# A change to a kernel

A Trainium2 kernel in raw Bass. Each change is traced through the code before it is run; then its result is given, and at the end why.

## The inputs

The reference program's inputs, by name, type and shape:

~~~text
x: float32 [3125, 256]
src: int32 [100000]
dst: int32 [100000]
edge_weight: float32 [100000]
L0_gnn_wq: float32 [256, 256]
L0_gnn_bq: float32 [256]
L0_gnn_wk: float32 [256, 256]
L0_gnn_bk: float32 [256]
L0_gnn_wv: float32 [256, 256]
L0_gnn_bv: float32 [256]
L0_gnn_ws: float32 [256, 256]
L0_gnn_bs: float32 [256]
L0_gnn_we: float32 [1, 1]
L0_gnn_be: float32 [1]
L0_gnn_g1: float32 [256]
L0_gnn_b1: float32 [256]
L0_gnn_g2: float32 [256]
L0_gnn_b2: float32 [256]
L0_gnn_w_ff1: float32 [256, 512]
L0_gnn_b_ff1: float32 [512]
L0_gnn_w_ff2: float32 [512, 256]
L0_gnn_b_ff2: float32 [256]
L0_ffn_router_w: float32 [32, 256]
L0_ffn_router_b: float32 [32]
L0_ffn_W1: float32 [32, 256, 64]
L0_ffn_b1: float32 [32, 64]
L0_ffn_W2: float32 [32, 64, 256]
L0_ffn_b2: float32 [32, 256]
~~~

## The kernel

This version passes the check below. Parts that the changes do not touch are left out, as marked.

~~~python
import concourse.bass as bass
from concourse import mybir
from contextlib import ExitStack
F32 = mybir.dt.float32
BF16 = mybir.dt.bfloat16
I32 = mybir.dt.int32
U32 = mybir.dt.uint32
ALU = mybir.AluOpType
ACT = mybir.ActivationFunctionType
AX = mybir.AxisListType.X
N, D, E = 3125, 256, 100000
FF = 2 * D
NEXP, HID = 32, 64
EPS = 1e-5
RSQRT = float(0x5F3759DF)
NEWTON = 3
P = 128
TILE = 125
NT = N // TILE
KH = D // P
CHUNK = 128
SUB = 2
PC = 8
PP = 98
EROW = PC * CHUNK
NC = PP * PC
SPAN = SUB * CHUNK
PS = PC // SUB
NS = PP * PS
WIN = 5
NW = N // WIN
STEPS = -(-E // SPAN) + NW - 1
GROUP = 2
GC = GROUP * SUB
LOADG = 4
BODY = 2 * LOADG
NG = -(-STEPS // (BODY * GROUP)) * BODY
TURNS = NG // BODY
SLOTS = NG * GROUP
SBLK = SLOTS // P
LO = 128
ROW = NT * LO
DIST = 5
TABW = 2 * CHUNK + 3 * CHUNK // 2
BIG = 1e30
MAGIC = 12582912.0
SHIFT = 30.0
SCALE = float(D) ** -0.5
MT = (N + NEXP * (P - 1)) // P
ZROWS = MT * P // TURNS
XROW = HID + 1
W_ROW = KH * HID + D + 1
SCH = [(c, min(512, ROW - c)) for c in range(0, ROW, 512)]
TRG = [(g, min(4, NT - g)) for g in range(0, NT, 4)]
class Order:
    def __init__(self, eng, sem, per=None):
        self.eng, self.sem, self.per, self.base, self.n = eng, sem, per, 0, 0
    def begin(self, t):
        self.base, self.n = t * self.per, 0
    def end(self):
        assert self.n == self.per, (self.n, self.per)
    def __call__(self, ins, mark=None):
        ins.then_inc(self.sem, 1)
        self.n += 1
        self.eng.wait_ge(self.sem, self.base + self.n)
        if mark is not None:
            self.eng.sem_inc(mark, 1)
def gnn_moe(nc, x, src, dst, edge_weight, wq, bq, wk, bk, wv, bv, ws, bs, we, be, g1, b1, g2, b2,
            w_ff1, b_ff1, w_ff2, b_ff2, router_w, router_b, W1, eb1, W2, eb2, out):
    ctx = ExitStack()
    with ctx:
        def sb(name, shape, dt=F32):
            return ctx.enter_context(nc.sbuf_tensor(name, shape, dt))
        def sem(name):
            return ctx.enter_context(nc.semaphore(name))
        def sem2(name):
            return [sem(name + "0"), sem(name + "1")]
        edge_tab = nc.dram_tensor("edge_tab", [NC, TABW], F32)
        term_rows = nc.dram_tensor("term_rows", [3, SLOTS * SUB, CHUNK], BF16)
        dist_dram = nc.dram_tensor("dist_dram", [DIST, LO], BF16)
        last_lin = nc.dram_tensor("last_lin", [NW], U32)
        adj = nc.dram_tensor("adj", [SLOTS * WIN, ROW], F32)
        xs_dram = nc.dram_tensor("xs_dram", [MT * P, D], F32)
        ys_dram = nc.dram_tensor("ys_dram", [MT * P, D], F32)
        w_dram = nc.dram_tensor("w_dram", [NEXP * P, W_ROW], F32)
        q_dram = nc.dram_tensor("q_dram", [NT, P, KH * TILE], F32)
# ... lines 87 to 94 left out
        before = sb("before", [P, P])
# ... lines 96 to 102 left out
        rw_sb = sb("rw_sb", [P, KH, NEXP])
# ... lines 104 to 112 left out
        row = {k: v[0] for k, v in rows.items()}
        kT = sb("kT", [P, KH, NT, LO])
        V_buf = sb("V", [P, NT * D])
        V = V_buf[0:TILE, :].rearrange("p (t d) -> p t d", d=D)
        x1 = sb("x1", [TILE, NT, D])
        ARENA = 21888
        arena = sb("arena", [P, ARENA])
        at = [0]
        def view(cols, rows_=P):
            at[0] += cols
            assert at[0] <= ARENA, at[0]
            return arena[0:rows_, at[0] - cols:at[0]]
# ... lines 125 to 147 left out
        STAGES = 4
# ... lines 149 to 151 left out
        LOADW = LOADG * GC * CHUNK
# ... lines 153 to 156 left out
        Z = view(2 * ROW).rearrange("p (s c) -> p s c", s=2)
        PT = view(2 * NT * TILE).rearrange("p (s j d) -> p s j d", s=2, j=NT)
        at[0] = 0
        def two(*shape):
            n = 2
            for d in shape:
                n *= d
            v = view(n)
            if len(shape) == 1:
                return v.rearrange("p (s c) -> p s c", s=2)
            return v.rearrange("p (s a c) -> p s a c", s=2, a=shape[0])
        gT, x1T, xfT = two(FF // P, TILE), two(KH, TILE), two(KH, TILE)
        x1c, xf = two(D), two(D)
        x_all = view(NT * D, TILE).rearrange("p (t d) -> p t d", d=D)
        xf_all = x_all
        owner = view(MT * NEXP).rearrange("p (j e) -> p j e", e=NEXP)
        RT = NT * NEXP
        k_flat = kT[:, :, :, :].rearrange("p k j l -> p (k j l)")
        lg, work, hot, total, upto, fresh = (k_flat[:, i * RT:(i + 1) * RT] for i in range(6))
        by_tile = lambda ap: ap.rearrange("p (t e) -> p t e", e=NEXP)
        by_exp = lambda ap: ap.rearrange("p (e t) -> p e t", t=NT)
        ES = 8
        xs, ws_e = (V_buf[:, a:a + ES * n].rearrange("p (s c) -> p s c", s=ES) for a, n in ((0, D), (ES * D, W_ROW + 1)))
        xsT, hid, ys = (view(ES * n).rearrange("p (s c) -> p s c", s=ES) for n in (KH * P, P, D))
# ... lines 181 to 194 left out
        qs = sb("qs", [P, 2, KH, TILE])
        qT = sb("qT", [P, 2, KH, TILE])
        st = sb("st", [TILE, NT, 6])
        st2 = sb("st2", [TILE, NT, 6])
        mean = sb("mean", [TILE, NT])
        var = sb("var", [TILE, NT])
        dif = sb("dif", [TILE, NT])
        rstd = sb("rstd", [TILE, NT])
# ... lines 203 to 209 left out
        yt = sb("yt", [TILE, D])
# ... lines 211 to 220 left out
        bank = [ctx.enter_context(nc.psum_tensor(f"bank{i}", [P, 512], F32)) for i in range(8)]
        XLOADS = 5
# ... lines 223 to 226 left out
        dve_mark, pool_mark = sem("dve_mark"), sem("pool_mark")
        dve_ord, diag_set, rows_bc, dist_set = sem("dve_ord"), sem("diag_set"), sem("rows_bc"), sem("dist_set")
# ... lines 229 to 235 left out
        nodes_in = [sem(f"nodes_in{i}") for i in range(XLOADS)]
        excluded, xb_set = sem("excluded"), sem("xb_set")
# ... lines 238 to 246 left out
         x1_ready) = (sem(n) for n in (
            "gidx_set", "s_ready", "s_used", "nmax_set", "e_ready", "p_ready", "front_ord", "tr_ready", "pt_ready",
            "attn_done", "o_used", "back_ord", "x1_ready"))
        x_in = [sem(f"x_in{i}") for i in range(XLOADS)]
        n1_ord, y2_ord, x1n_set = sem("n1_ord"), sem("y2_ord"), sem("x1n_set")
        (x1c_set, x1T_ps, x1T_set, f1_ps, g_set, f2_ps, y2_used, xf_set, xfc_set, xfT_ps, xfT_set, lg_ps,
         lg_set) = (sem(n) for n in (
            "x1c_set", "x1T_ps", "x1T_set", "f1_ps", "g_set", "f2_ps", "y2_used", "xf_set", "xfc_set", "xfT_ps", "xfT_set",
            "lg_ps", "lg_set"))
        (zeros_set, xs_zeroed, w_made, hot_set, ranks_ps, own_set, pos_set, xs_stored, ones_row, oidx_set, xsT_ps, xsT_set,
         hid_ps, hid_set, o_ps, ys_set, gathered, o_set, out_done) = (sem(n) for n in (
            "zeros_set", "xs_zeroed", "w_made", "hot_set", "ranks_ps", "own_set", "pos_set", "xs_stored", "ones_row", "oidx_set",
            "xsT_ps", "xsT_set", "hid_ps", "hid_set", "o_ps", "ys_set", "gathered", "o_set", "out_done"))
        xs_in, w_in, ys_stored = ([sem(f"{n}{q}") for q in range(ES)] for n in ("xs_in", "w_in", "ys_stored"))
        o_in = [sem(f"o_in{i}") for i in range(XLOADS)]
        NWB = NW // TILE
        NCONST = 7
        x_t = x.rearrange("(t p) d -> p t d", p=TILE)
        xs_v, ys_v = (v.ap().rearrange("(j p) d -> p j d", p=P) for v in (xs_dram, ys_dram))
        out_t = out.rearrange("(t p) d -> p t d", p=TILE)
        adj_v = adj.ap().rearrange("(s d) (h l) -> (d h) s l", d=WIN, l=LO)
        q_v = q_dram.ap().rearrange("t p c -> p t c")
        edge_tab_v = edge_tab.ap().rearrange("(p k) c -> p k c", k=PC)
        def node_tile(v, t):
            return v[:, bass.ds(t, 1), :].rearrange("p t d -> p (t d)")
        KV_FIRST = 3
        def skewed(eng, front, back, pause=None):
            def pair(i):
                front(2 * i + 1, 1, i)
                back(2 * i, 0, i)
                front(2 * i + 2, 0, i + 1)
                back(2 * i + 1, 1, i)
            front(0, 0, 0)
            pair(0)
            begin = 1
            if pause:
                with eng.Fori(begin, KV_FIRST) as i:
                    pair(i)
                begin = KV_FIRST
                pause()
            with eng.Fori(begin, NT // 2) as i:
                pair(i)
            back(NT - 1, 0, NT // 2)
        def pipeline(eng, *stages, n=NT, per=2):
            most = max(lag for _, lag in stages)
            begin = -(-(most + 3) // per)
            end = n // per
            def at_time(i, r):
                for step, lag in stages:
                    c = r - lag
                    if not (isinstance(i, int) and not 0 <= per * i + c < n):
                        step(per * i + c, c % per, i + c // per)
            for t in range(per * begin):
                at_time(t // per, t % per)
            with eng.Fori(begin, end) as i:
                for r in range(per):
                    at_time(i, r)
            for t in range(per * end, n + most):
                at_time(t // per, t % per)
        def staged(norm_, front, back):
            def step(t, s, u, v):
                if not (isinstance(t, int) and t + 1 >= NT):
                    front(t + 1, 1 - s, v)
                if not (isinstance(t, int) and t + 2 >= NT):
                    norm_(t + 2, s, u + 1)
                back(t, s, u)
# ... lines 313 to 318 left out
        def each(eng, step):
            for t in range(3):
                step(t, t % 2, t // 2)
            with eng.Fori(1, NT // 2) as i:
                step(2 * i + 1, 1, i)
                step(2 * i + 2, 0, i + 1)
        def turns(eng, step):
            def turn(i):
                for j in range(BODY):
                    step(i * BODY + j, j, i)
            turn(0)
            with eng.Fori(1, TURNS - 1) as i:
                turn(i)
            turn(TURNS - 1)
        def wait_from(eng, s, value):
            if not (isinstance(value, int) and value <= 0):
                eng.wait_ge(s, value)
        def product_bank(j):
            return bank[j % 2 + 4 * (j % STAGES // 2)]
        def j_bank(first, s):
            return first + s % 2
# ... lines 340 to 360 left out
        def _(sp):
# ... lines 362 to 393 left out
            def load_rows(n, s):
                sp.dma_start(dist_rows[2:DIST, s, :], term_rows.ap().rearrange("c i e -> c (i e)")[
                    :, bass.ds(n * LOADW, LOADW)]).then_inc(rows_in[s], 16)
            sp.wait_ge(terms_stored, 16 * SUB * SBLK)
            sp.wait_ge(tabT_done, SBLK)
# ... lines 399 to 401 left out
            def put(g, j, i):
                if j == 0:
                    sp.dma_start(xs_dram.ap()[bass.ds(i * ZROWS, ZROWS), :], zeros[0:ZROWS, 0:D]).then_inc(xs_zeroed, 16)
                if j % LOADG == 2 and not (isinstance(i, int) and i == TURNS - 1):
                    sp.wait_ge(dist_done, g + 2)
                    load_rows(2 * i + j // LOADG + 2, j // LOADG)
                sp.wait_ge(sums_ready, g + 1)
                sp.dma_start(adj_v[:, bass.ds(g * GROUP, GROUP), :],
                             stage[0:TILE, j % STAGES, :, :]).then_inc(stored[j % STAGES], 16)
            turns(sp, put)
            def load_q(t, s, u):
                wait_from(sp, s_ready, len(SCH) * (t - 1))
                sp.dma_start(qT[:, s, :, :].rearrange("p k t -> p (k t)"),
                             q_v[:, bass.ds(t, 1), :].rearrange("p t c -> p (t c)")).then_inc(q_in[s], 16)
                if isinstance(t, int):
                    for dst_ap, src_ap in w_parts[2 * t:2 * t + 2]:
                        sp.dma_start(dst_ap, src_ap, allow_slow_non_contiguous=True).then_inc(w_made, 16)
# ... lines 419 to 421 left out
            sp.wait_ge(x1_ready, NT)
            for i in range(XLOADS):
                c = slice(i * NT // XLOADS, (i + 1) * NT // XLOADS)
                sp.dma_start(x_all[:, c, :], x_t[:, c, :]).then_inc(x_in[i], 16)
            sp.wait_ge(xs_stored, 16 * NT)
            def load_xs(j, s, u):
                wait_from(sp, xsT_ps, j - ES + 1)
                sp.dma_start(xs[:, s, :], node_tile(xs_v, j)).then_inc(xs_in[s], 16)
            def put_ys(j, s, u):
                sp.wait_ge(ys_set, j + 1)
                sp.dma_start(node_tile(ys_v, j), ys[:, s, :]).then_inc(ys_stored[s], 16)
            pipeline(sp, (load_xs, 0), (put_ys, 6), n=MT, per=ES)
            for i in range(XLOADS):
                c = slice(i * NT // XLOADS, (i + 1) * NT // XLOADS)
                sp.wait_ge(o_set, i + 1)
                sp.dma_start(out_t[:, c, :], x1[:, c, :]).then_inc(out_done, 16)
            sp.wait_ge(out_done, 16 * XLOADS)
        @block.gpsimd
        def _(pool):
            nc.gpsimd.memset(ident[:, :], 0.0).then_inc(pool_ord, 1)
            nc.gpsimd.memset(before[:, :], 1.0).then_inc(pool_ord, 1)
            nc.gpsimd.memset(zeros[:, :], 0.0).then_inc(zeros_set, 1)
            pool.wait_ge(pool_ord, 2)
            nc.gpsimd.affine_select(out=ident[:, :], in_=ident[:, :], compare_op=ALU.not_equal, fill=1.0, base=0,
                                    pattern=[[-1, P]], channel_multiplier=1).then_inc(consts_set, 1)
            nc.gpsimd.memset(ones[:, :], 1.0).then_inc(consts_set, 1)
            nc.gpsimd.iota(iota_c[:, :], [[1, PS], [PS, PP]], base=0, channel_multiplier=0,
                           allow_small_or_imprecise_dtypes=True).then_inc(consts_set, 1)
            nc.gpsimd.iota(iota_row[:, :], [[1, P]], base=0, channel_multiplier=0,
                           allow_small_or_imprecise_dtypes=True).then_inc(consts_set, 1)
            nc.gpsimd.iota(step_col[:, :], [[P, SBLK]], base=0, channel_multiplier=1,
                           allow_small_or_imprecise_dtypes=True).then_inc(consts_set, 1)
            nc.gpsimd.iota(win_col[:, :], [[TILE, NWB]], base=0, channel_multiplier=1,
                           allow_small_or_imprecise_dtypes=True).then_inc(consts_set, 1)
            nc.gpsimd.memset(kT[:, :, :, TILE:LO], 0.0).then_inc(consts_set, 1)
            pool.wait_ge(kv_params_in, 16 * len(first_params))
            pool.wait_ge(consts_set, NCONST)
            for k in range(KH):
                d = ws_sb[:, k, k * P:(k + 1) * P]
                nc.gpsimd.tensor_tensor(d, d, ident[:, :], ALU.add).then_inc(ws_set, 1)
            nc.gpsimd.affine_select(out=before[:, :], in_=before[:, :], compare_op=ALU.is_gt, fill=0.0, base=0,
                                    pattern=[[1, P]], channel_multiplier=-1).then_inc(ws_set, 1)
            pool.wait_ge(idx_set, 1)
            pool.wait_ge(tab_stored, 16)
            for b in range(SBLK):
                for u in range(SUB):
                    nc.gpsimd.indirect_dma_start(
                        gath[:, b, u, :], None, edge_tab.ap()[:, :],
                        bass.IndirectOffsetOnAxis(ap=cidx[:, u, b:b + 1], axis=0)).then_inc(gath_in[b], 16)
            pool.wait_ge(tabT_done, SBLK)
            pool.wait_ge(terms_stored, 16 * SUB * SBLK)
            nc.gpsimd.memset(dist_rows[0:2, :, :], 1.0).then_inc(ones_set, 1)
            pool.wait_ge(arow_set, 1)
            for q in range(STAGES):
                pool.wait_ge(stored[q], 16 * (NG // STAGES))
            def fetch(t, s, u):
                wait_from(pool, p_ready, t - 1)
                nc.gpsimd.tensor_copy(gidx[0:TILE, s:s + 1], arow[0:TILE, bass.ds(t, 1)]).then_inc(gidx_set, 1)
                pool.wait_ge(gidx_set, t + 1)
                pool.sem_inc(pool_mark, 1)
                nc.gpsimd.indirect_dma_start(
                    A_sb[0:TILE, s, :], None, adj.ap()[:, :],
                    bass.IndirectOffsetOnAxis(ap=gidx[0:TILE, s:s + 1], axis=0)).then_inc(a_in[s], 16)
            each(pool, fetch)
            def pick(t, s, u):
                pool.wait_ge(x1n_set, t + 1)
                wait_from(pool, x1T_ps, t - 1)
                pool.sem_inc(pool_mark, 1)
                nc.gpsimd.tensor_copy(x1c[0:TILE, s, :], node_tile(x1, t)).then_inc(x1c_set, 1)
            def offset(t, s, u):
                if isinstance(t, int) and t == 0:
                    for i in range(XLOADS):
                        pool.wait_ge(x_in[i], 16)
                nc.gpsimd.tensor_tensor(node_tile(x_all, t), node_tile(x_all, t), row["b2"][0:TILE, :], ALU.add).then_inc(xb_set, 1)
            pool.wait_ge(params_in, 16 * len(params))
            pipeline(pool, (pick, 0), (offset, 5))
            pool.wait_ge(xs_zeroed, 16 * TURNS)
            pool.wait_ge(pos_set, 1)
            for t in range(NT):
                nc.gpsimd.indirect_dma_start(xs_dram.ap()[:, :], bass.IndirectOffsetOnAxis(ap=pos_i[:, t:t + 1], axis=0),
                                             xf_all[:, t, :], None).then_inc(xs_stored, 16)
            pool.wait_ge(w_made, 16 * len(w_parts))
            pool.wait_ge(own_set, 1)
            def weights(j, s, u):
                wait_from(pool, o_ps, j - ES + 1)
                nc.gpsimd.tensor_copy(oidx[:, s:s + 1], own_row[:, bass.ds(j, 1)]).then_inc(oidx_set, 1)
                pool.wait_ge(oidx_set, j + 1)
                pool.sem_inc(pool_mark, 1)
                nc.gpsimd.indirect_dma_start(ws_e[:, s, 0:W_ROW], None, w_dram.ap()[:, :],
                                             bass.IndirectOffsetOnAxis(ap=oidx[:, s:s + 1], axis=0)).then_inc(w_in[s], 16)
            pipeline(pool, (weights, 0), n=MT, per=ES)
            for s in range(ES):
                pool.wait_ge(ys_stored[s], 16 * (MT // ES))
            for i in range(XLOADS):
                for t in range(i * NT // XLOADS, (i + 1) * NT // XLOADS):
                    nc.gpsimd.indirect_dma_start(xf_all[:, t, :], None, ys_dram.ap()[:, :],
                                                 bass.IndirectOffsetOnAxis(ap=pos_i[:, t:t + 1], axis=0)).then_inc(o_in[i], 16)
        @block.scalar
        def _(act):
# ... lines 521 to 526 left out
            act.wait_ge(kv_params_in, 16 * len(first_params))
            act.wait_ge(consts_set, NCONST)
            nc.scalar.mul(bqs_col[:, :], bq_col[:, :], SCALE).then_inc(q_ready, 1)
            act.wait_ge(stats_set, 1)
            def n_norm(t, s, u):
                wait_from(act, hT_ps, t - 1)
                nc.scalar.activation(h[:, s, :], node_tile(V, t), ACT.Identity, bias=nmr[:, bass.ds(t, 1)],
                                     scale=rstd[:, bass.ds(t, 1)]).then_inc(h_ready, 1)
            def n_front(t, s, u):
                act.wait_ge(hT_ps, t + 1)
                wait_from(act, vs_ps, t - 1)
                nc.scalar.copy(hT[:, s, :, :], bank[2 + s][:, 0:KH * TILE].rearrange("p (k t) -> p k t", k=KH)).then_inc(hT_ready, 1)
# ... lines 539 to 558 left out
            def turn_of_nodes(i):
                step(2 * i, 0, i, i)
                step(2 * i + 1, 1, i, i + 1)
# ... lines 562 to 572 left out
                def steps(tab):
                    return tab[:, b * SUB * P:(b + 1) * SUB * P].rearrange("p (i u) -> p i u", u=SUB)
# ... lines 575 to 577 left out
            def columns(g, j, i):
                s, q = j % 2, j % STAGES
                act.wait_ge(dist_done, g + 1)
                wait_from(act, prod_done, g - STAGES + 1)
                for k in range(GC):
                    i = g * GC + k
                    ins = nc.scalar.activation(Ys[:, q, k, :], bank[2 + s][:, k * LO:(k + 1) * LO], ACT.Relu,
                                               scale=nval_tab[:, bass.ds(i, 1)])
                ins.then_inc(y_ready, 1)
            turns(act, columns)
            def exps(t, s, b):
                c, n = SCH[b]
                ins = nc.scalar.activation(Z[0:TILE, s, c:c + n], Z[0:TILE, s, c:c + n], ACT.Exp, bias=nmax[:, s:s + 1])
                if b == len(SCH) - 1:
                    ins.then_inc(e_ready, 1)
            def weights(t, s, t_next):
                wait_from(act, attn_done, t - 1)
                for g, (j, n) in enumerate(TRG):
                    act.wait_ge(tr_ready, len(TRG) * t + g + 1)
                    nc.scalar.copy(PT[0:TILE, s, j:j + n, :], bank[4 + g % 2][0:TILE, 0:n * TILE].rearrange(
                        "p (n d) -> p n d", n=n)).then_inc(pt_ready, 1)
                    if t_next is not None and g:
                        if g == 1:
                            act.wait_ge(nmax_set, t_next + 1)
                        exps(t_next, 1 - s, g - 1)
                if t_next is not None:
                    exps(t_next, 1 - s, len(SCH) - 1)
# ... lines 605 to 614 left out
            act.wait_ge(params_in, 16 * len(params))
            def f_copy(t, s, u):
                act.wait_ge(x1T_ps, t + 1)
                wait_from(act, f1_ps, t - 1)
                nc.scalar.copy(x1T[:, s, :, :], bank[s][:, 0:KH * TILE].rearrange("p (k t) -> p k t", k=KH)).then_inc(x1T_set, 1)
            def f_gelu(t, s, u):
                act.wait_ge(f1_ps, t + 1)
                wait_from(act, f2_ps, t - 1)
                for m in range(FF // P):
                    ins = nc.scalar.activation(gT[:, s, m, :], bank[2 + s][:, m * TILE:(m + 1) * TILE], ACT.Gelu_apprx_tanh,
                                               bias=bf1_col[:, m:m + 1])
                ins.then_inc(g_set, 1)
            pipeline(act, (f_gelu, 1), (f_copy, 0))
            def r_pick(t, s, u):
                act.wait_ge(xf_set, t + 1)
                wait_from(act, xfT_ps, t - 1)
                nc.scalar.copy(xf[0:TILE, s, :], node_tile(xf_all, t)).then_inc(xfc_set, 1)
            def r_copy(t, s, u):
                act.wait_ge(xfT_ps, t + 1)
                wait_from(act, lg_ps, t - 1)
                nc.scalar.copy(xfT[:, s, :, :], bank[6 + s][:, 0:KH * TILE].rearrange("p (k t) -> p k t", k=KH)).then_inc(xfT_set, 1)
            pipeline(act, (r_pick, 0), (r_copy, 1))
            act.wait_ge(ones_row, 1)
            def e_copy(j, s, u):
                act.wait_ge(xsT_ps, j + 1)
                wait_from(act, hid_ps, j - ES + 1)
                nc.scalar.copy(xsT[:, s, :], bank[j_bank(0, s)][:, 0:KH * P]).then_inc(xsT_set, 1)
            def e_relu(j, s, u):
                act.wait_ge(hid_ps, j + 1)
                wait_from(act, o_ps, j - ES + 1)
                nc.scalar.activation(hid[0:HID, s, :], bank[j_bank(2, s)][0:HID, 0:P], ACT.Relu,
                                     bias=w2s[0:HID, s, D:D + 1]).then_inc(hid_set, 1)
            pipeline(act, (e_relu, 1), (e_copy, 0), n=MT, per=ES)
        @block.vector
        def _(dve):
            V_ = nc.vector
# ... lines 651 to 655 left out
            def rounded(ap, in_ap, mul, add):
                od(V_.tensor_scalar(ap, in_ap, mul, add, ALU.mult, ALU.add))
                od(V_.tensor_scalar_add(ap, ap, MAGIC))
                od(V_.tensor_scalar_add(ap, ap, -MAGIC))
            def statistics(st):
                od(V_.tensor_tensor(mean[:, :], st[:, :, 1], st[:, :, 4], ALU.add))
                od(V_.tensor_scalar_mul(mean[:, :], mean[:, :], 0.5))
                od(V_.tensor_tensor(dif[:, :], st[:, :, 1], st[:, :, 4], ALU.subtract))
                od(V_.tensor_tensor(var[:, :], st[:, :, 2], st[:, :, 5], ALU.add))
                od(V_.scalar_tensor_tensor(dif[:, :], dif[:, :], 0.25, dif[:, :], ALU.mult, ALU.mult))
                od(V_.tensor_scalar(var[:, :], var[:, :], 1.0 / D, EPS, ALU.mult, ALU.add))
                od(V_.tensor_tensor(var[:, :], var[:, :], dif[:, :], ALU.add))
                od(V_.tensor_single_scalar(rstd[:, :].bitcast(I32), var[:, :].bitcast(I32), 1, ALU.logical_shift_right))
                od(V_.tensor_scalar(rstd[:, :].bitcast(I32), rstd[:, :].bitcast(I32), -1.0, RSQRT, ALU.mult, ALU.add))
                for _ in range(NEWTON):
                    od(V_.tensor_tensor(dif[:, :], rstd[:, :], rstd[:, :], ALU.mult))
                    od(V_.tensor_tensor(dif[:, :], dif[:, :], var[:, :], ALU.mult))
                    od(V_.tensor_scalar(dif[:, :], dif[:, :], -0.5, 1.5, ALU.mult, ALU.add))
                    od(V_.tensor_tensor(rstd[:, :], rstd[:, :], dif[:, :], ALU.mult))
            def st_tile(t):
                return st[:, bass.ds(t, 1), :].rearrange("p t c -> p (t c)")
            def st2_tile(t):
                return st2[:, bass.ds(t, 1), :].rearrange("p t c -> p (t c)")
            def normalised(out_ap, in_ap, t):
                return V_.tensor_scalar(out_ap, in_ap, mean[:, bass.ds(t, 1)], rstd[:, bass.ds(t, 1)],
                                        ALU.subtract, ALU.mult)
            for i in range(XLOADS):
                dve.wait_ge(nodes_in[i], 16)
                with dve.Fori(i * NT // XLOADS, (i + 1) * NT // XLOADS) as t:
                    V_.bn_stats(st_tile(t), node_tile(V, t)).then_inc(dve_ord, 1)
            od.n += NT
            dve.wait_ge(dve_ord, od.n)
            statistics(st)
            V_.scalar_tensor_tensor(nmr[:, :], mean[:, :], -1.0, rstd[:, :], ALU.mult, ALU.mult).then_inc(stats_set, 1)
            dve.wait_ge(consts_set, NCONST)
            i1 = iota_row[0:1, :]
            od(V_.tensor_tensor(cmp_o[0:1, 0:P], i1, i1, ALU.mult))
# ... lines 693 to 783 left out
            def one_hot(g, s, k):
                cols = slice(k * SUB, (k + 1) * SUB)
                ins = V_.tensor_tensor(Xs[:, s, cols, :], iota_row[:, 0:TILE].unsqueeze(1).to_broadcast([P, SUB, TILE]),
                                       code_tab[:, bass.ds(g * GC + k * SUB, SUB)].unsqueeze(2).to_broadcast([P, SUB, TILE]),
                                       ALU.is_equal)
                if k == GROUP - 1:
                    ins.then_inc(x_ready, 1)
# ... lines 791 to 817 left out
            def exclude(t, s, u):
                dve.wait_ge(a_in[s], 16 * (u + 1))
                wait_from(dve, tr_ready, len(TRG) * (t - 1))
                V_.tensor_scalar(Z[0:TILE, s, :], A_sb[0:TILE, s, :], 0.0, -BIG, ALU.is_equal, ALU.mult).then_inc(excluded, 1)
# ... lines 822 to 834 left out
            def weigh(t, s, u):
                dve.wait_ge(e_ready, t + 1)
                V_.tensor_tensor_reduce(out=Z[0:TILE, s, :], in0=Z[0:TILE, s, :], in1=A_sb[0:TILE, s, :], scale=1.0,
                                        scalar=0.0, op0=ALU.mult, op1=ALU.add, accum_out=den[:, s:s + 1]).then_inc(p_ready, 1)
# ... lines 839 to 852 left out
                b_ord.end()
            pipeline(dve, (guard, 1), (exclude, 0), (weigh, 1), (back, 2))
            statistics(st)
            n1_o = Order(dve, n1_ord, 2)
            y2_o = Order(dve, y2_ord, 2)
            def x1_norm(t, s, u):
                n1_o.begin(t)
                n1_o(normalised(node_tile(x1, t), node_tile(x1, t), t))
                n1_o(V_.tensor_tensor(node_tile(x1, t), node_tile(x1, t), row["g1"][0:TILE, :], ALU.mult))
                V_.tensor_tensor(node_tile(x1, t), node_tile(x1, t), row["b1"][0:TILE, :], ALU.add).then_inc(x1n_set, 1)
                n1_o.end()
            def y2_sum(t, s, u):
                y2_o.begin(t)
                dve.wait_ge(f2_ps, t + 1)
                dve.wait_ge(x1c_set, t + 1)
                V_.tensor_tensor(yt[:, :], bank[4 + s][0:TILE, 0:D], node_tile(x1, t), ALU.add).then_inc(y2_used, 1)
                dve.wait_ge(y2_used, t + 1)
                y2_o(V_.tensor_tensor(node_tile(x1, t), yt[:, :], row["bf2"][0:TILE, :], ALU.add), dve_mark)
                y2_o(V_.bn_stats(st2_tile(t), node_tile(x1, t)))
                y2_o.end()
            pipeline(dve, (x1_norm, 0), (y2_sum, 4))
            statistics(st2)
            def all_tiles(row_):
                return row_[0:TILE, :].unsqueeze(1).to_broadcast([TILE, NT, D])
            with dve.Fori(0, NT) as t:
                normalised(node_tile(x1, t), node_tile(x1, t), t).then_inc(dve_ord, 1)
            od.n += NT
            dve.wait_ge(dve_ord, od.n)
            od(V_.tensor_tensor(x1[:, :, :], x1[:, :, :], all_tiles(row["g2"]), ALU.mult))
            dve.wait_ge(xb_set, NT)
            od(V_.tensor_tensor(x1[:, :, :], x1[:, :, :], x_all, ALU.add))
            with dve.Fori(0, NT) as t:
                V_.bn_stats(st_tile(t), node_tile(x1, t)).then_inc(dve_ord, 1)
            od.n += NT
            dve.wait_ge(dve_ord, od.n)
            statistics(st)
            od(V_.memset(hid[HID:XROW, :, :], 1.0))
            dve.sem_inc(ones_row, 1)
            def r_norm(t, s, u):
                normalised(node_tile(xf_all, t), node_tile(x1, t), t).then_inc(xf_set, 1)
            def r_logits(t, s, u):
                dve.wait_ge(lg_ps, t + 1)
                V_.tensor_tensor(node_tile(by_tile(lg), t)[0:TILE, :], bank[4 + s][0:TILE, 0:NEXP], row["rb"][0:TILE, :],
                                 ALU.add).then_inc(lg_set, 1)
            pipeline(dve, (r_norm, 0), (r_logits, 4))
            dve.wait_ge(lg_set, NT)
            lg_t, work_t, hot_t = (by_tile(ap)[0:TILE] for ap in (lg, work, hot))
            e_bc = iota_row[0:TILE, 0:NEXP].unsqueeze(1).to_broadcast([TILE, NT, NEXP])
            def over_experts(ap):
                return ap[:, :].unsqueeze(2).to_broadcast([TILE, NT, NEXP])
            FAR = 1024.0
# ... lines 904 to 935 left out
            def e_out(j, s, u):
                dve.wait_ge(o_ps, j + 1)
                wait_from(dve, ys_stored[s], 16 * u)
                V_.tensor_scalar_max(ys[:, s, :], bank[j_bank(4, s)][:, 0:D], 0.0).then_inc(ys_set, 1)
# ... lines 940 to 945 left out
        def _(pe):
# ... lines 947 to 949 left out
            def transposed(src_ap, ps):
                for k in range(KH):
                    ins = tr(ps[:, k * TILE:(k + 1) * TILE], src_ap[:, k * P:(k + 1) * P], ident[0:TILE, 0:TILE])
                return ins
            pe.wait_ge(kv_params_in, 16 * len(first_params))
            pe.wait_ge(ws_set, KH)
            def n_front(t, s, u):
                pe.wait_ge(h_ready, t + 1)
                wait_from(pe, hT_ready, t - 1)
                transposed(h[:, s, :], bank[2 + s]).then_inc(hT_ps, 1)
# ... lines 960 to 974 left out
            def spread():
                pe.wait_ge(diag_set, 1)
                mm(bank[0][:, 0:NS], ones[0:PP, :], s_diag, start=True, stop=True).then_inc(rows_bc, 1)
                pe.wait_ge(diag_set, 2)
                mm(bank[1][:, 0:4 * PP], ones[0:PP, :], s_diag[:, 0:4 * PP], start=True, stop=True).then_inc(rows_bc, 1)
# ... lines 980 to 1001 left out
            def distances(g, s, j, loads):
                if j % LOADG == 0:
                    pe.wait_ge(rows_in[j // LOADG], 16 * loads)
                wait_from(pe, y_ready, g - 1)
                for k in range(GC):
                    c = ((j % LOADG) * GC + k) * CHUNK
                    ins = mm(bank[2 + s][:, k * LO:(k + 1) * LO], dist_rows[:, j // LOADG, c:c + CHUNK], dist_rhs[:, :],
                             start=True, stop=True)
                ins.then_inc(dist_done, 1)
            distances(0, 0, 0, 1)
            distances(1, 1, 1, 1)
            def product(g, j, i):
                s = j % 2
                pe.wait_ge(y_ready, g + 1)
                if not (isinstance(i, int) and i == TURNS - 1 and j >= BODY - 2):
                    distances(g + 2, s, (j + 2) % BODY, i + 1 + (j + 2) // BODY)
                pe.wait_ge(x_ready, g + 1)
                wait_from(pe, sums_ready, g - STAGES + 1)
                for k in range(GC):
                    o = product_bank(j)[0:TILE, k // SUB * LO:(k // SUB + 1) * LO]
                    ins = mm(o, Xs[:, j % STAGES, k, :], Ys[:, j % STAGES, k, :], start=(k % SUB == 0), stop=(k % SUB == SUB - 1))
                ins.then_inc(prod_done, 1)
# ... lines 1024 to 1026 left out
            def front(t, s, u):
                pe.wait_ge(q_in[s], 16 * (u + 1))
                for b, (c, n) in enumerate(SCH):
                    ahead = len(SCH) - 4
                    wait_from(pe, s_used, len(SCH) * t + (b - 3 if b >= 4 else min(b + 1 - ahead, 0)))
                    for k in range(KH):
                        ins = mm(bank[b % 4][0:TILE, 0:n], qT[:, s, k, :],
                                 kT[:, k, c // LO:(c + n) // LO, :].rearrange("p j l -> p (j l)"),
                                 start=(k == 0), stop=(k == KH - 1))
                    ins.then_inc(s_ready, 1)
# ... lines 1037 to 1039 left out
                def weigh(g):
                    j0, n = TRG[g]
                    pe.wait_ge(pt_ready, len(TRG) * t + g + 1)
                    for j in range(j0, j0 + n):
                        ins = mm(bank[6 + s][0:TILE, 0:D], PT[0:TILE, s, j, :], V[:, j, :], start=(j == 0), stop=(j == NT - 1))
                    return ins
# ... lines 1046 to 1058 left out
            pe.wait_ge(params_in, 16 * len(params))
            def f_tr(t, s, u):
                pe.wait_ge(x1c_set, t + 1)
                wait_from(pe, x1T_set, t - 1)
                transposed(x1c[0:TILE, s, :], bank[s]).then_inc(x1T_ps, 1)
            def f_1(t, s, u):
                pe.wait_ge(x1T_set, t + 1)
                wait_from(pe, g_set, t - 1)
                for m in range(FF // P):
                    for k in range(KH):
                        ins = mm(bank[2 + s][:, m * TILE:(m + 1) * TILE], wf1_sb[:, k, m * P:(m + 1) * P], x1T[:, s, k, :],
                                 start=(k == 0), stop=(k == KH - 1))
                ins.then_inc(f1_ps, 1)
            def f_2(t, s, u):
                pe.wait_ge(g_set, t + 1)
                wait_from(pe, y2_used, t - 1)
                for m in range(FF // P):
                    ins = mm(bank[4 + s][0:TILE, 0:D], gT[:, s, m, :], wf2_sb[:, m, :], start=(m == 0), stop=(m == FF // P - 1))
                ins.then_inc(f2_ps, 1)
            pipeline(pe, (f_1, 1), (f_tr, 0), (f_2, 2))
            pe.wait_ge(y2_used, NT)
            def r_tr(t, s, u):
                pe.wait_ge(xfc_set, t + 1)
                wait_from(pe, xfT_set, t - 1)
                transposed(xf[0:TILE, s, :], bank[6 + s]).then_inc(xfT_ps, 1)
            def r_logits(t, s, u):
                pe.wait_ge(xfT_set, t + 1)
                wait_from(pe, lg_set, t - 1)
                for k in range(KH):
                    ins = mm(bank[4 + s][0:TILE, 0:NEXP], xfT[:, s, k, :], rw_sb[:, k, :], start=(k == 0), stop=(k == KH - 1))
                ins.then_inc(lg_ps, 1)
            pipeline(pe, (r_tr, 0), (r_logits, 1))
            pe.wait_ge(hot_set, 1)
            pe.wait_ge(ws_set, KH + 1)
            half = (NT + 1) // 2 * NEXP
# ... lines 1094 to 1099 left out
            def e_tr(j, s, u):
                pe.wait_ge(xs_in[s], 16 * (u + 1))
                wait_from(pe, xsT_set, j - 1)
                for k in range(KH):
                    ins = tr(bank[j_bank(0, s)][:, k * P:(k + 1) * P], xs[:, s, k:D:KH], ident[:, :])
                ins.then_inc(xsT_ps, 1)
            def e_1(j, s, u):
                pe.wait_ge(xsT_set, j + 1)
                pe.wait_ge(w_in[s], 16 * (u + 1))
                wait_from(pe, hid_set, j - 1)
                for k in range(KH):
                    ins = mm(bank[j_bank(2, s)][0:HID, 0:P], w1s[:, s, k * HID:(k + 1) * HID], xsT[:, s, k * P:(k + 1) * P],
                             start=(k == 0), stop=(k == KH - 1))
                ins.then_inc(hid_ps, 1)
            def e_2(j, s, u):
                pe.wait_ge(hid_set, j + 1)
                wait_from(pe, ys_set, j - 1)
                mm(bank[j_bank(4, s)][:, 0:D], hid[0:XROW, s, :], w2s[0:XROW, s, 0:D], start=True, stop=True).then_inc(o_ps, 1)
            pipeline(pe, (e_1, 1), (e_tr, 0), (e_2, 2), n=MT, per=ES)
    return nc
_INS = ['x', 'src', 'dst', 'edge_weight', 'L0_gnn_wq', 'L0_gnn_bq', 'L0_gnn_wk', 'L0_gnn_bk', 'L0_gnn_wv', 'L0_gnn_bv',
# ... lines 1121 to 1123 left out
def kernel(**inputs):
# ... lines 1125 to 1130 left out
    for name in _INS:
        a = _np.ascontiguousarray(inputs[name])
        arrays[f"in_{name}"] = a
        args.append(nc.dram_tensor(f"in_{name}", a.shape, _mybir.dt.from_np(a.dtype), kind="ExternalInput").ap())
    out = nc.dram_tensor("out_0", (3125, 256), _mybir.dt.float32, kind="ExternalOutput").ap()
# ... lines 1136 to 1139 left out
~~~

## The check

Each version is built for the chip and then run in the instruction-level simulator with its race detector on. The run must end, and the outputs must be finite and agree with the reference within bounds. A version can fail by a data race, a semaphore race, a deadlock, NaN or inf, wrong values, a read of memory that it has not written, or a refusal by the build. The simulator fills memory that was never written with NaN and refuses most reads of bytes that still belong to an earlier tile. The race detector takes semaphore waits and drains, with what follows from them, as order. Queue order serves between TensorE's matmuls and transposes, except in the row-tile case below; on another engine it does not order a compute instruction's write after an earlier compute instruction's read, whatever the distance. It also counts as data races, when nothing orders them, two engines on one PSUM bank and 32-partition quadrant, reads included; two matmuls from different row tiles of one tiling mode into one bank and quadrant; and two Pool instructions in which different Q7 cores both read or both write the same 16 partitions, the cores being counted from each operand's start partition. A wait on an engine's compute instruction covers its earlier compute instructions. Most reads of SBUF or PSUM bytes last written under another tensor's name are refused, padding included.

## Change 1, to the kernel above

~~~diff
--- before.py
+++ after.py
@@ -195,7 +195,10 @@
         qs = sb("qs", [P, 2, KH, TILE])
         qT = sb("qT", [P, 2, KH, TILE])
         st = sb("st", [TILE, NT, 6])
-        st2 = sb("st2", [TILE, NT, 6])
+        st2, st3 = sb("st2", [TILE, 2, 6]), sb("st3", [TILE, 2, 6])
+        mv2, mv3 = sb("mv2", [TILE, 2, 2]), sb("mv3", [TILE, 2, 2])
+        minus_half = sb("minus_half", [TILE, 1])
+        rs2, rs3 = sb("rs2", [TILE, 2]), sb("rs3", [TILE, 2])
         mean = sb("mean", [TILE, NT])
         var = sb("var", [TILE, NT])
         dif = sb("dif", [TILE, NT])
@@ -247,20 +250,21 @@
          x1_ready) = (sem(n) for n in (
             "gidx_set", "s_ready", "s_used", "nmax_set", "e_ready", "p_ready", "front_ord", "tr_ready", "pt_ready",
             "attn_done", "o_used", "back_ord", "x1_ready"))
-        x_in = [sem(f"x_in{i}") for i in range(XLOADS)]
-        n1_ord, y2_ord, x1n_set = sem("n1_ord"), sem("y2_ord"), sem("x1n_set")
+        n1_ord, n2_ord, x1n_set, x1b_set = sem("n1_ord"), sem("n2_ord"), sem("x1n_set"), sem("x1b_set")
+        st2_set, mv2_set, rs2_set, st3_set, mv3_set, rs3_set = (sem(n) for n in (
+            "st2_set", "mv2_set", "rs2_set", "st3_set", "mv3_set", "rs3_set"))
         (x1c_set, x1T_ps, x1T_set, f1_ps, g_set, f2_ps, y2_used, xf_set, xfc_set, xfT_ps, xfT_set, lg_ps,
          lg_set) = (sem(n) for n in (
             "x1c_set", "x1T_ps", "x1T_set", "f1_ps", "g_set", "f2_ps", "y2_used", "xf_set", "xfc_set", "xfT_ps", "xfT_set",
             "lg_ps", "lg_set"))
         (zeros_set, xs_zeroed, w_made, hot_set, ranks_ps, own_set, pos_set, xs_stored, ones_row, oidx_set, xsT_ps, xsT_set,
-         hid_ps, hid_set, o_ps, ys_set, gathered, o_set, out_done) = (sem(n) for n in (
+         hid_ps, hid_set, o_ps, ys_set, o_set, out_done) = (sem(n) for n in (
             "zeros_set", "xs_zeroed", "w_made", "hot_set", "ranks_ps", "own_set", "pos_set", "xs_stored", "ones_row", "oidx_set",
-            "xsT_ps", "xsT_set", "hid_ps", "hid_set", "o_ps", "ys_set", "gathered", "o_set", "out_done"))
+            "xsT_ps", "xsT_set", "hid_ps", "hid_set", "o_ps", "ys_set", "o_set", "out_done"))
         xs_in, w_in, ys_stored = ([sem(f"{n}{q}") for q in range(ES)] for n in ("xs_in", "w_in", "ys_stored"))
         o_in = [sem(f"o_in{i}") for i in range(XLOADS)]
         NWB = NW // TILE
-        NCONST = 7
+        NCONST = 8
         x_t = x.rearrange("(t p) d -> p t d", p=TILE)
         xs_v, ys_v = (v.ap().rearrange("(j p) d -> p j d", p=P) for v in (xs_dram, ys_dram))
         out_t = out.rearrange("(t p) d -> p t d", p=TILE)
@@ -269,6 +273,7 @@
         edge_tab_v = edge_tab.ap().rearrange("(p k) c -> p k c", k=PC)
         def node_tile(v, t):
             return v[:, bass.ds(t, 1), :].rearrange("p t d -> p (t d)")
+        R_LAG = 8
         KV_FIRST = 3
         def skewed(eng, front, back, pause=None):
             def pair(i):
@@ -422,7 +427,7 @@
             sp.wait_ge(x1_ready, NT)
             for i in range(XLOADS):
                 c = slice(i * NT // XLOADS, (i + 1) * NT // XLOADS)
-                sp.dma_start(x_all[:, c, :], x_t[:, c, :]).then_inc(x_in[i], 16)
+                sp.dma_start(x_all[:, c, :], x_t[:, c, :]).then_inc(nodes_in[i], 16)
             sp.wait_ge(xs_stored, 16 * NT)
             def load_xs(j, s, u):
                 wait_from(sp, xsT_ps, j - ES + 1)
@@ -454,6 +459,7 @@
             nc.gpsimd.iota(win_col[:, :], [[TILE, NWB]], base=0, channel_multiplier=1,
                            allow_small_or_imprecise_dtypes=True).then_inc(consts_set, 1)
             nc.gpsimd.memset(kT[:, :, :, TILE:LO], 0.0).then_inc(consts_set, 1)
+            nc.gpsimd.memset(minus_half[:, :], -0.5).then_inc(consts_set, 1)
             pool.wait_ge(kv_params_in, 16 * len(first_params))
             pool.wait_ge(consts_set, NCONST)
             for k in range(KH):
@@ -488,13 +494,30 @@
                 wait_from(pool, x1T_ps, t - 1)
                 pool.sem_inc(pool_mark, 1)
                 nc.gpsimd.tensor_copy(x1c[0:TILE, s, :], node_tile(x1, t)).then_inc(x1c_set, 1)
-            def offset(t, s, u):
+            def ffn_offset(t, s, u):
+                pool.wait_ge(x1c_set, t + 1)
+                pool.sem_inc(pool_mark, 1)
+                nc.gpsimd.tensor_tensor(node_tile(x1, t), node_tile(x1, t), row["bf2"][0:TILE, :], ALU.add).then_inc(x1b_set, 1)
+            def norm_offset(t, s, u):
                 if isinstance(t, int) and t == 0:
                     for i in range(XLOADS):
-                        pool.wait_ge(x_in[i], 16)
+                        pool.wait_ge(nodes_in[i], 32)
                 nc.gpsimd.tensor_tensor(node_tile(x_all, t), node_tile(x_all, t), row["b2"][0:TILE, :], ALU.add).then_inc(xb_set, 1)
+            def inverse_spread(rs, mv, s, done, t):
+                nc.gpsimd.tensor_scalar_add(rs[:, s:s + 1], mv[:, s, 1:2], EPS).then_inc(done, 1)
+                pool.wait_ge(done, 2 * t + 1)
+                pool.sem_inc(pool_mark, 1)
+                nc.gpsimd.tensor_tensor(rs[:, s:s + 1], rs[:, s:s + 1], minus_half[:, :], ALU.pow).then_inc(done, 1)
+            def spread_2(t, s, u):
+                pool.wait_ge(mv2_set, t + 1)
+                pool.sem_inc(pool_mark, 1)
+                inverse_spread(rs2, mv2, s, rs2_set, t)
+            def spread_3(t, s, u):
+                pool.wait_ge(mv3_set, t + 1)
+                pool.sem_inc(pool_mark, 1)
+                inverse_spread(rs3, mv3, s, rs3_set, t)
             pool.wait_ge(params_in, 16 * len(params))
-            pipeline(pool, (pick, 0), (offset, 5))
+            pipeline(pool, (pick, 0), (ffn_offset, 0), (spread_2, 4), (norm_offset, 4), (spread_3, 5))
             pool.wait_ge(xs_zeroed, 16 * TURNS)
             pool.wait_ge(pos_set, 1)
             for t in range(NT):
@@ -624,7 +647,6 @@
                     ins = nc.scalar.activation(gT[:, s, m, :], bank[2 + s][:, m * TILE:(m + 1) * TILE], ACT.Gelu_apprx_tanh,
                                                bias=bf1_col[:, m:m + 1])
                 ins.then_inc(g_set, 1)
-            pipeline(act, (f_gelu, 1), (f_copy, 0))
             def r_pick(t, s, u):
                 act.wait_ge(xf_set, t + 1)
                 wait_from(act, xfT_ps, t - 1)
@@ -633,7 +655,7 @@
                 act.wait_ge(xfT_ps, t + 1)
                 wait_from(act, lg_ps, t - 1)
                 nc.scalar.copy(xfT[:, s, :, :], bank[6 + s][:, 0:KH * TILE].rearrange("p (k t) -> p k t", k=KH)).then_inc(xfT_set, 1)
-            pipeline(act, (r_pick, 0), (r_copy, 1))
+            pipeline(act, (f_gelu, 1), (f_copy, 0), (r_copy, R_LAG + 1), (r_pick, R_LAG))
             act.wait_ge(ones_row, 1)
             def e_copy(j, s, u):
                 act.wait_ge(xsT_ps, j + 1)
@@ -674,8 +696,6 @@
                     od(V_.tensor_tensor(rstd[:, :], rstd[:, :], dif[:, :], ALU.mult))
             def st_tile(t):
                 return st[:, bass.ds(t, 1), :].rearrange("p t c -> p (t c)")
-            def st2_tile(t):
-                return st2[:, bass.ds(t, 1), :].rearrange("p t c -> p (t c)")
             def normalised(out_ap, in_ap, t):
                 return V_.tensor_scalar(out_ap, in_ap, mean[:, bass.ds(t, 1)], rstd[:, bass.ds(t, 1)],
                                         ALU.subtract, ALU.mult)
@@ -853,48 +873,52 @@
                 b_ord.end()
             pipeline(dve, (guard, 1), (exclude, 0), (weigh, 1), (back, 2))
             statistics(st)
-            n1_o = Order(dve, n1_ord, 2)
-            y2_o = Order(dve, y2_ord, 2)
+            od(V_.memset(hid[HID:XROW, :, :], 1.0))
+            dve.sem_inc(ones_row, 1)
+            n1_o = Order(dve, n1_ord, 1)
+            n2_o = Order(dve, n2_ord, 2)
+            def scaled_and_offset(order, t, mean_, rstd_, scale, offset):
+                v = node_tile(x1, t)
+                order(V_.scalar_tensor_tensor(v, v, mean_, scale, ALU.subtract, ALU.mult))
+                return V_.scalar_tensor_tensor(v, v, rstd_, offset, ALU.mult, ALU.add)
             def x1_norm(t, s, u):
                 n1_o.begin(t)
-                n1_o(normalised(node_tile(x1, t), node_tile(x1, t), t))
-                n1_o(V_.tensor_tensor(node_tile(x1, t), node_tile(x1, t), row["g1"][0:TILE, :], ALU.mult))
-                V_.tensor_tensor(node_tile(x1, t), node_tile(x1, t), row["b1"][0:TILE, :], ALU.add).then_inc(x1n_set, 1)
+                scaled_and_offset(n1_o, t, mean[:, bass.ds(t, 1)], rstd[:, bass.ds(t, 1)], row["g1"][0:TILE, :],
+                                  row["b1"][0:TILE, :]).then_inc(x1n_set, 1)
                 n1_o.end()
             def y2_sum(t, s, u):
-                y2_o.begin(t)
                 dve.wait_ge(f2_ps, t + 1)
-                dve.wait_ge(x1c_set, t + 1)
-                V_.tensor_tensor(yt[:, :], bank[4 + s][0:TILE, 0:D], node_tile(x1, t), ALU.add).then_inc(y2_used, 1)
+                dve.wait_ge(x1b_set, t + 1)
+                V_.tensor_tensor(node_tile(x1, t), bank[4 + s][0:TILE, 0:D], node_tile(x1, t), ALU.add).then_inc(y2_used, 1)
                 dve.wait_ge(y2_used, t + 1)
-                y2_o(V_.tensor_tensor(node_tile(x1, t), yt[:, :], row["bf2"][0:TILE, :], ALU.add), dve_mark)
-                y2_o(V_.bn_stats(st2_tile(t), node_tile(x1, t)))
-                y2_o.end()
-            pipeline(dve, (x1_norm, 0), (y2_sum, 4))
-            statistics(st2)
-            def all_tiles(row_):
-                return row_[0:TILE, :].unsqueeze(1).to_broadcast([TILE, NT, D])
-            with dve.Fori(0, NT) as t:
-                normalised(node_tile(x1, t), node_tile(x1, t), t).then_inc(dve_ord, 1)
-            od.n += NT
-            dve.wait_ge(dve_ord, od.n)
-            od(V_.tensor_tensor(x1[:, :, :], x1[:, :, :], all_tiles(row["g2"]), ALU.mult))
-            dve.wait_ge(xb_set, NT)
-            od(V_.tensor_tensor(x1[:, :, :], x1[:, :, :], x_all, ALU.add))
-            with dve.Fori(0, NT) as t:
-                V_.bn_stats(st_tile(t), node_tile(x1, t)).then_inc(dve_ord, 1)
-            od.n += NT
-            dve.wait_ge(dve_ord, od.n)
-            statistics(st)
-            od(V_.memset(hid[HID:XROW, :, :], 1.0))
-            dve.sem_inc(ones_row, 1)
+                dve.sem_inc(dve_mark, 1)
+                V_.bn_stats(st2[:, s, :], node_tile(x1, t)).then_inc(st2_set, 1)
+            def y2_var(t, s, u):
+                dve.wait_ge(st2_set, t + 1)
+                dve.sem_inc(dve_mark, 1)
+                V_.bn_aggr(mv2[:, s, :], st2[:, s, :]).then_inc(mv2_set, 1)
+            def x2_sum(t, s, u):
+                n2_o.begin(t)
+                dve.wait_ge(rs2_set, 2 * t + 2)
+                dve.wait_ge(xb_set, t + 1)
+                n2_o(scaled_and_offset(n2_o, t, mv2[:, s, 0:1], rs2[:, s:s + 1], row["g2"][0:TILE, :], node_tile(x_all, t)),
+                     dve_mark)
+                V_.bn_stats(st3[:, s, :], node_tile(x1, t)).then_inc(st3_set, 1)
+                n2_o.end()
+            def x2_var(t, s, u):
+                dve.wait_ge(st3_set, t + 1)
+                wait_from(dve, xf_set, t - 1)
+                dve.sem_inc(dve_mark, 1)
+                V_.bn_aggr(mv3[:, s, :], st3[:, s, :]).then_inc(mv3_set, 1)
             def r_norm(t, s, u):
-                normalised(node_tile(xf_all, t), node_tile(x1, t), t).then_inc(xf_set, 1)
+                dve.wait_ge(rs3_set, 2 * t + 2)
+                V_.tensor_scalar(node_tile(xf_all, t), node_tile(x1, t), mv3[:, s, 0:1], rs3[:, s:s + 1],
+                                 ALU.subtract, ALU.mult).then_inc(xf_set, 1)
             def r_logits(t, s, u):
                 dve.wait_ge(lg_ps, t + 1)
-                V_.tensor_tensor(node_tile(by_tile(lg), t)[0:TILE, :], bank[4 + s][0:TILE, 0:NEXP], row["rb"][0:TILE, :],
+                V_.tensor_tensor(node_tile(by_tile(lg), t)[0:TILE, :], bank[6 + s][0:TILE, D:D + NEXP], row["rb"][0:TILE, :],
                                  ALU.add).then_inc(lg_set, 1)
-            pipeline(dve, (r_norm, 0), (r_logits, 4))
+            pipeline(dve, (r_logits, R_LAG + 3), (r_norm, 7), (y2_sum, 4), (x1_norm, 0), (y2_var, 4), (x2_sum, 5), (x2_var, 5))
             dve.wait_ge(lg_set, NT)
             lg_t, work_t, hot_t = (by_tile(ap)[0:TILE] for ap in (lg, work, hot))
             e_bc = iota_row[0:TILE, 0:NEXP].unsqueeze(1).to_broadcast([TILE, NT, NEXP])
@@ -1075,19 +1099,17 @@
                 for m in range(FF // P):
                     ins = mm(bank[4 + s][0:TILE, 0:D], gT[:, s, m, :], wf2_sb[:, m, :], start=(m == 0), stop=(m == FF // P - 1))
                 ins.then_inc(f2_ps, 1)
-            pipeline(pe, (f_1, 1), (f_tr, 0), (f_2, 2))
-            pe.wait_ge(y2_used, NT)
             def r_tr(t, s, u):
                 pe.wait_ge(xfc_set, t + 1)
-                wait_from(pe, xfT_set, t - 1)
+                wait_from(pe, lg_set, t - 1)
                 transposed(xf[0:TILE, s, :], bank[6 + s]).then_inc(xfT_ps, 1)
             def r_logits(t, s, u):
                 pe.wait_ge(xfT_set, t + 1)
-                wait_from(pe, lg_set, t - 1)
                 for k in range(KH):
-                    ins = mm(bank[4 + s][0:TILE, 0:NEXP], xfT[:, s, k, :], rw_sb[:, k, :], start=(k == 0), stop=(k == KH - 1))
+                    ins = mm(bank[6 + s][0:TILE, D:D + NEXP], xfT[:, s, k, :], rw_sb[:, k, :], start=(k == 0), stop=(k == KH - 1))
                 ins.then_inc(lg_ps, 1)
-            pipeline(pe, (r_tr, 0), (r_logits, 1))
+            pipeline(pe, (r_logits, R_LAG + 1), (f_1, 1), (f_tr, 0), (f_2, 2), (r_tr, R_LAG))
+            pe.wait_ge(y2_used, NT)
             pe.wait_ge(hot_set, 1)
             pe.wait_ge(ws_set, KH + 1)
             half = (NT + 1) // 2 * NEXP
~~~

### Trace

1. The diff, in order.
 - Buffers: `st2` shrinks to [125,2,6]; `st3`, `mv2`, `mv3`, `rs2`, `rs3` and `minus_half` are new.
 - Semaphores: `x_in`, `y2_ord` and `gathered` go; `n2_ord`, `x1b_set` and six statistics semaphores arrive; `NCONST` goes 7 to 8; `R_LAG = 8`.
 - SP: the x reload increments `nodes_in[i]`.
 - Pool: a memset of `minus_half`; stages `ffn_offset`, `spread_2`, `norm_offset`, `spread_3`.
 - ACT: two pipelines become one, `(f_gelu, 1), (f_copy, 0), (r_copy, 9), (r_pick, 8)`.
 - DVE: the `hid` memset moves up; one pipeline with lags 11, 7, 4, 0, 4, 5, 5.
 - PE: one pipeline, `(r_logits, 9), (f_1, 1), (f_tr, 0), (f_2, 2), (r_tr, 8)`; logits move from bank 4+s to bank 6+s columns 256:288.

2. Constants and reused semaphores. Pool's increments of `consts_set` were two memset/select, four iotas and the kT memset, 7; with `minus_half` 8, which matches `NCONST`. `nodes_in[i]` reaches 16 early and DVE waits for it before its first statistics. The second 16 comes only after `sp.wait_ge(x1_ready, NT)`, long after that, and `norm_offset(0)` waits for 32. No wait there can be met by the wrong increment.

3. Pipeline bounds. For DVE `most` is 11, so `begin` = 7: times 0..13 are unrolled, the loop covers 14..23, the tail 24..35. Pool has `begin` 4, so `norm_offset(0)` at time 4 still sees an integer t and does its waits. ACT and PE have `most` 9 and `begin` 6: times 0..11 unrolled. In the loop the smallest index at time 12 is 3, the largest at time 23 is 23, so no index leaves 0..24.

4. Do the small double-buffered statistics get overwritten while still being read? `bn_stats` of `y2_sum(t)` writes `st2[s]`, last read by `bn_aggr(t-2)`. `x2_sum(t-2)`, one DVE time earlier, waits `rs2_set >= 2*(t-2)+2`, which Pool gives only after `mv2_set >= t-1`. That closes it. `mv2[s]` was read by Pool (covered by the same wait) and by `x2_sum(t-2)`, whose first op `n2_o` waits for. `rs2[s]` is rewritten after `mv2_set >= t+1`, behind `n2_o`'s waits. For slot 3, `x2_var(t)` has `wait_from(dve, xf_set, t - 1)`, so `r_norm(t-2)` has read `mv3` and `rs3`; `st3` is covered by `r_norm(t-2)` waiting on `rs3_set` earlier in the same DVE time. These hold.

5. x1 and x_all. `ffn_offset` writes x1 after `pool.wait_ge(x1c_set, t + 1)`, so the copy has finished reading. DVE adds in place after `x1b_set`, waits `y2_used`, then reads. `r_norm(t)` writes `xf_all`, the same bytes as `x_all`, after the second op of `x2_sum(t)` was waited for by the outer `n2_o`, which counts 2 per tile as `per=2` says. No open pair appears.

6. Bank 6+s. PE's transpose waits `lg_set >= t-1`, so DVE's read of tile t-2's logits in the same bank is finished, and ACT's copy of t-2 came before those logits through `xfT_set`. The logits matmul of t waits `xfT_set >= t+1`, after ACT's read. The transposes and logits of one tile use columns 0:250 and 256:288; a start flag that clears the bank's bits does not erase transposed data, per the Trainium skill's page on PSUM. No two engines meet in the bank.

7. Operands. Pool's new ops all use SBUF, and DVE's take at most one PSUM input. `minus_half` is [125,1] and written before `consts_set` is waited for. Whether Pool takes `ALU.pow` between tensors, the Trainium skill does not say.

8. Does the merged order of stages keep every wait reachable? First DVE against Pool at time T. `x2_sum(T-5)` needs `spread_2(T-5)`, Pool time T-1, which needs `y2_var(T-5)`, DVE time T-1. `r_norm(T-7)` needs `spread_3(T-7)`, Pool time T-2. `y2_sum(T-4)` needs `f_2(T-4)`, PE time T-2. All look backwards, so DVE and Pool alone do not lock.

9. PE against DVE. At PE time T, `r_tr(T-8)` waits `lg_set >= T-9`, given by DVE `r_logits(T-10)` at DVE time T+1. That step comes first in its time and needs PE `r_logits(T-10)` from PE time T-1, and DVE time T needs PE only up to T-2. Reachable.

10. PE against ACT. The order inside one time is the order of the stage list, since `at_time` runs `for step, lag in stages`. At PE time 9 the queue holds, in order: `r_logits(0)`, `f_1(8)`, `f_tr(9)`, `f_2(7)`, `r_tr(1)`. At ACT time 9 it holds: `f_gelu(8)`, `f_copy(9)`, `r_copy(0)`, `r_pick(1)`.

11. Waits at that point. PE `r_logits(0)` begins with `pe.wait_ge(xfT_set, t + 1)`, that is `xfT_set >= 1`. The only increment is in `r_copy`, and `r_copy(0)` is at ACT time 9, lag 9, behind `f_gelu(8)`. `f_gelu(8)` begins with `act.wait_ge(f1_ps, t + 1)`, that is `f1_ps >= 9`. `f1_ps` rises by one per `f_1`; at PE times 1..8 `f_1(0)..f_1(7)` ran, giving 8. The ninth is `f_1(8)` at PE time 9, behind `r_logits(0)`.

12. Can either engine pass its wait by another route? Is `f_1(8)` perhaps emitted at an earlier PE time? With lag 1 it is emitted at time 9 and the list puts `r_logits` before it. Is `r_copy(0)` emitted at ACT time 8? Time 8 gives index -1, which is skipped. Each engine has its own instruction stream, and a semaphore wait in it holds what follows. TensorE's reorder window pulls only weight loads ahead, and matmuls stay in program order, per the Trainium skill's page on TensorE. So `f_1(8)`'s matmuls cannot overtake the wait of `r_logits(0)`.

13. Is time 9 reached at all? At time 8 PE runs `f_1(7)`, `f_tr(8)`, `f_2(6)`, `r_tr(0)`. `r_tr(0)` needs `r_pick(0)`, which is at ACT time 8 after `f_gelu(7)` and `f_copy(8)`; both are served by PE steps ahead of `r_tr(0)`. `r_pick(0)` needs `r_norm(0)`, DVE time 7, whose inputs come from earlier times. So PE reaches time 9 and stops there, with `xfT_set` at 0 and `f1_ps` at 8. The former separate pipelines had no such crossing: all feed-forward work came before the logits on both engines.

14. Weighing. The cycle PE `r_logits(0)` → ACT `r_copy(0)` → ACT `f_gelu(8)` → PE `f_1(8)` → PE `r_logits(0)` follows from program order alone and holds on every schedule. Pool, DVE and SP then starve behind it. The pairs in steps 4 to 6 are ordered, so no race is met earlier; the one unsettled point is the build's view of `ALU.pow` on Pool. The forecast is a hang in the ninth trip of the merged feed-forward and router pipeline.

Verdict before the run: it deadlocks (chance of passing: 3 in 100).

### Result

The version deadlocked.

~~~text
DeadlockException: Deadlock detected!
simulate(): machine quiescent with 15 timeline(s) still parked — deadlock:
  Core 0: PE waits for ACT, ACT waits for PE.
  The program has branches, so an instruction said to be still to come may never run.
  Core 0: PE is stuck at I-5941 (Matmult, kernel.py:1109): xfT_set (Sem206) is 0 and must be >= 1. ACT I-2262 (TensorCopy, kernel.py:657) would add 1, but comes 7 instructions after I-2253, where ACT is stuck; 14 more instructions would add to it.
  Core 0: ACT is stuck at I-2253 (EventSemaphore, just before kernel.py:647): f1_ps (Sem199) is 8 and must be >= 9. PE I-5952 (Matmult, kernel.py:1093) would add 1, but comes 10 instructions after I-5941, where PE is stuck; 6 more instructions would add to it.
  Core 0: SP is stuck at I-311 (DMACopy, kernel.py:434): xs_stored (Sem216) is 0 and must be >= 400. PL I-929 (DMACopy, kernel.py:524) would add 16, but comes 74 instructions after I-807, where PL is stuck; 24 more instructions would add to it.
  Core 0: DVE is stuck at I-4150 (TensorTensor, kernel.py:919): lg_ps (Sem207) is 0 and must be >= 1. PE I-5942 (Matmult, kernel.py:1109) would add 1, but comes 1 instruction after I-5941, where PE is stuck; 14 m
~~~

## Trying a fix

Step 11 found it: I-5941 is `r_logits(0)` on PE, needing `xfT_set` 1 from ACT's I-2262, while ACT's I-2253 waits for `f1_ps` 9 from PE's I-5952. The repair must put `r_copy` ahead of `f_gelu`, matching PE's order, since its transposes finish one time earlier.

~~~diff
--- before.py
+++ after.py
@@ -656,5 +656,5 @@
                 wait_from(act, lg_ps, t - 1)
                 nc.scalar.copy(xfT[:, s, :, :], bank[6 + s][:, 0:KH * TILE].rearrange("p (k t) -> p k t", k=KH)).then_inc(xfT_set, 1)
-            pipeline(act, (f_gelu, 1), (f_copy, 0), (r_copy, R_LAG + 1), (r_pick, R_LAG))
+            pipeline(act, (r_copy, R_LAG + 1), (f_gelu, 1), (f_copy, 0), (r_pick, R_LAG))
             act.wait_ge(ones_row, 1)
             def e_copy(j, s, u):
~~~

At ACT time T, `r_copy(T-9)` needs only `r_tr(T-9)` from PE time T-1 and logits of T-11, so PE's first stage is served before `f_gelu(T-1)` waits for `f_1(T-1)`. `r_pick` stays last, behind the steps that PE serves before `r_tr`. Buffers, counts and waits do not change. The remaining risk is a race or a wrong value past the old stop, such as the early write of `hid`, whose arena neighbours are partly left out. Chance of passing: 87 in 100.

The patched version passed the check.

The run confirms that the merged pipeline ends, with no race and correct outputs, in the simulator; the patched version was not run on a chip. The early write of `hid`, feared because of left-out arena lines, did no harm. The patch cures the cycle and keeps every wait and the whole merge; `f_gelu` now queues behind `r_copy`. The try's "must" is too strong, for by the printed waits moving PE's `r_logits` behind both `f_1` and `f_tr` would also do (untested). Behind `f_1` alone it would not: `r_copy(0)` also stands behind `f_copy(9)`, which waits for `x1T_ps` 10 from `f_tr(9)`, and that would still come after `r_logits(0)`.

## Why change 1 failed

An engine's instructions behind an unmet semaphore wait do not start, so the order of a stage list is itself a dependence, and two lists that cross through waits close a cycle. The rule comes from the code's waits plus in-order engines. The Trainium skill's page on TensorE says that ScalarE's queue is strict FIFO and that matmuls keep program order, only weight loads being pulled ahead.

Before the change, PE and ACT each finished the feed-forward pipeline before the router's, so no logits step stood ahead of an `f_1`.

On a chip. A chip would therefore hang too (not run).

The trace in hindsight. Step 11 decided it, with step 10's queue order. Step 13 rightly showed that time 9 is reached.

One slip, in step 14: "a hang in the ninth trip". Times start at 0, so time 9 is the tenth; it is `f_1(8)` that is the ninth call of its kind.

The doubt left in step 7 over `ALU.pow` on Pool is settled for the build and the simulator: DVE was parked waiting for `lg_ps`, past `r_norm(0)`, which waits for `rs3_set`, and the patched version passed. Its behaviour on a chip is not run.

To carry over. When separate pipelines on two engines are merged into one, write out each engine's stage order at each time a lagged stage becomes active, and check that no wait in one engine's list, at its head or further on, needs a step of the other engine that sits behind a wait which only a later step of the first engine can meet, directly or through a third engine.
